# Reordered start-up DMA issue on the sync queue of the attention phase: batch 0's key-half copies and raw weight loads

A Trainium2 kernel in raw Bass, reviewed for correctness before it was run.

## The reference

~~~python
import numpy as np
import jax
import jax.numpy as jnp
def _softmax(x, axis=-1):
    return jax.nn.softmax(x, axis=axis)
def _gelu(x):
    return jax.nn.gelu(x, approximate=True)
def _silu(x):
    return jax.nn.silu(x)
def _sigmoid(x):
    return jax.nn.sigmoid(x)
def _layernorm(x, axis=-1, eps=1e-05):
    m = jnp.mean(x, axis=axis, keepdims=True)
    v = jnp.var(x, axis=axis, keepdims=True)
    return (x - m) / jnp.sqrt(v + eps)
def _scatter_add(tgt, idx, src, axis=0):
    return tgt.at[idx].add(src)
def _segment_sum(src, seg, n):
    return jax.ops.segment_sum(src, seg, n)
kernel_name = 'mk_seq_postln_d1_jaxref_r4_8599d7'
def setup_inputs(seed: int=0):
    np.random.seed(seed)
    _w = jnp.asarray
    def _L0_attn_setup():
        import jax, jax.numpy as jnp
        import numpy as np
        import math
        E = 256
        H = 64
        B = 4
        S = 512
        key = jax.random.key(seed)
        ks = jax.random.split(key, 9)
        x = jax.random.normal(ks[0], (B, S, E), dtype=jnp.float32)
        def he(k, fan_in, shape):
            return jax.random.normal(k, shape, dtype=jnp.float32) * jnp.sqrt(2.0 / fan_in)
        wq = he(ks[1], E, (E, H))
        bq = jnp.zeros((H,), jnp.float32)
        wk = he(ks[2], E, (E, H))
        bk = jnp.zeros((H,), jnp.float32)
        wv = he(ks[3], E, (E, H))
        bv = jnp.zeros((H,), jnp.float32)
        wo = he(ks[4], H, (H, E))
        bo = jnp.zeros((E,), jnp.float32)
        return {'x': x, 'wq': wq, 'bq': bq, 'wk': wk, 'bk': bk, 'wv': wv, 'bv': bv, 'wo': wo, 'bo': bo}
    _L0_attn_in = _L0_attn_setup()
    def _L0_ffn_setup():
        import jax, jax.numpy as jnp
        import numpy as np
        DIM = 256
        DEPTH = 2
        HEADS = 8
        DIM_HEAD = 64
        WINDOW = 128
        INNER = HEADS * DIM_HEAD
        HID = int(DIM * 4 * 2 / 3)
        B, N = (2, 2048)
        QK_SCALE = 8.0
        def shift_token(t):
            t1, t2 = jnp.split(t, 2, axis=-1)
            t2 = jnp.pad(t2, ((0, 0), (1, 0), (0, 0)))[:, :-1]
            return jnp.concatenate([t1, t2], axis=-1)
        def l2norm(t):
            return t / jnp.clip(jnp.linalg.norm(t, axis=-1, keepdims=True), 1e-12)
        def rotate_half(x):
            x1, x2 = jnp.split(x, 2, axis=-1)
            return jnp.concatenate([-x2, x1], axis=-1)
        def rotary_xpos(q, k):
            n = q.shape[-2]
            half_idx = jnp.arange(0, DIM_HEAD, 2, dtype=jnp.float32)
            inv_freq = 1.0 / 10000.0 ** (half_idx / DIM_HEAD)
            t = jnp.arange(n, dtype=jnp.float32)
            freqs = t[:, None] * inv_freq[None, :]
            freqs = jnp.concatenate([freqs, freqs], axis=-1)
            base = (half_idx + 0.4 * DIM_HEAD) / (1.4 * DIM_HEAD)
            power = (t - n // 2) / float(WINDOW // 2)
            scale = base[None, :] ** power[:, None]
            scale = jnp.concatenate([scale, scale], axis=-1)
            cos, sin = (jnp.cos(freqs), jnp.sin(freqs))
            q = q * cos * scale + rotate_half(q) * sin * scale
            k = k * cos / scale + rotate_half(k) * sin / scale
            return (q, k)
        def local_attention(q, k, v):
            b, h, n, d = q.shape
            w = n // WINDOW
            bq = q.reshape(b, h, w, WINDOW, d) * QK_SCALE
            bk = k.reshape(b, h, w, WINDOW, d)
            bv = v.reshape(b, h, w, WINDOW, d)
            def look_around(t):
                p = jnp.pad(t, ((0, 0), (0, 0), (1, 0), (0, 0), (0, 0)))
                return jnp.concatenate([p[:, :, :w], p[:, :, 1:]], axis=3)
            bk, bv = (look_around(bk), look_around(bv))
            bt = jnp.arange(n).reshape(w, WINDOW)
            btp = jnp.pad(bt, ((1, 0), (0, 0)), constant_values=-1)
            btk = jnp.concatenate([btp[:w], btp[1:]], axis=1)
            sim = jnp.einsum('bhwid,bhwjd->bhwij', bq, bk)
            i = bt[:, :, None]
            j = btk[:, None, :]
            mask = (i < j) | (i > j + WINDOW) | (j == -1)
            sim = jnp.where(mask, -jnp.finfo(sim.dtype).max, sim)
            attn = jax.nn.softmax(sim, axis=-1)
            out = jnp.einsum('bhwij,bhwjd->bhwid', attn, bv)
            return out.reshape(b, h, n, d)
        def _layer(x, wqkv, qs, ksc, wo, lg, lb, w1, b1, w2, b2):
            b, n, _ = x.shape
            h = shift_token(x)
            qkv = h @ wqkv
            q, k, v = jnp.split(qkv, 3, axis=-1)
            to_heads = lambda t: t.reshape(b, n, HEADS, DIM_HEAD).transpose(0, 2, 1, 3)
            q, k, v = (to_heads(q), to_heads(k), to_heads(v))
            q = l2norm(q) * qs
            k = l2norm(k) * ksc
            q, k = rotary_xpos(q, k)
            o = local_attention(q, k, v)
            o = o.transpose(0, 2, 1, 3).reshape(b, n, INNER)
            x = x + o @ wo
            h = shift_token(x)
            mu = h.mean(-1, keepdims=True)
            var = h.var(-1, keepdims=True)
            h = (h - mu) / jnp.sqrt(var + 1e-05) * lg + lb
            h = h @ w1 + b1
            a, g = jnp.split(h, 2, axis=-1)
            h = a * jax.nn.gelu(g, approximate=False)
            x = x + h @ w2 + b2
            return x
        key = jax.random.key(seed)
        ks = jax.random.split(key, 6)
        return {'x': jax.random.normal(ks[0], (B, N, DIM), jnp.float32), 'wqkv': jax.random.normal(ks[1], (DEPTH, DIM, 3 * INNER), jnp.float32) * 0.02, 'q_scale': jnp.ones((DEPTH, DIM_HEAD), jnp.float32), 'k_scale': jnp.ones((DEPTH, DIM_HEAD), jnp.float32), 'wo': jax.random.normal(ks[2], (DEPTH, INNER, DIM), jnp.float32) * 0.02, 'ln_g': jnp.ones((DEPTH, DIM), jnp.float32), 'ln_b': jnp.zeros((DEPTH, DIM), jnp.float32), 'w1': jax.random.normal(ks[3], (DEPTH, DIM, 2 * HID), jnp.float32) * 0.02, 'b1': jnp.zeros((DEPTH, 2 * HID), jnp.float32), 'w2': jax.random.normal(ks[4], (DEPTH, HID, DIM), jnp.float32) * 0.02, 'b2': jnp.zeros((DEPTH, DIM), jnp.float32)}
    _L0_ffn_in = _L0_ffn_setup()
    _d = {'L0_attn_x': _L0_attn_in['x'], 'L0_attn_wq': _L0_attn_in['wq'], 'L0_attn_bq': _L0_attn_in['bq'], 'L0_attn_wk': _L0_attn_in['wk'], 'L0_attn_bk': _L0_attn_in['bk'], 'L0_attn_wv': _L0_attn_in['wv'], 'L0_attn_bv': _L0_attn_in['bv'], 'L0_attn_wo': _L0_attn_in['wo'], 'L0_attn_bo': _L0_attn_in['bo'], 'L0_ffn_wqkv': _L0_ffn_in['wqkv'], 'L0_ffn_q_scale': _L0_ffn_in['q_scale'], 'L0_ffn_k_scale': _L0_ffn_in['k_scale'], 'L0_ffn_wo': _L0_ffn_in['wo'], 'L0_ffn_ln_g': _L0_ffn_in['ln_g'], 'L0_ffn_ln_b': _L0_ffn_in['ln_b'], 'L0_ffn_w1': _L0_ffn_in['w1'], 'L0_ffn_b1': _L0_ffn_in['b1'], 'L0_ffn_w2': _L0_ffn_in['w2'], 'L0_ffn_b2': _L0_ffn_in['b2']}
    _x0 = _d['L0_attn_x']
    _d['L0_attn_x'] = jax.random.normal(jax.random.fold_in(jax.random.key(seed), 1), (8, 1024, 256), dtype=_x0.dtype)
    del _x0
    return _d
def reference(L0_attn_x, L0_attn_wq, L0_attn_bq, L0_attn_wk, L0_attn_bk, L0_attn_wv, L0_attn_bv, L0_attn_wo, L0_attn_bo, L0_ffn_wqkv, L0_ffn_q_scale, L0_ffn_k_scale, L0_ffn_wo, L0_ffn_ln_g, L0_ffn_ln_b, L0_ffn_w1, L0_ffn_b1, L0_ffn_w2, L0_ffn_b2):
    def _L0_attn_ref(x, wq, bq, wk, bk, wv, bv, wo, bo):
        import jax, jax.numpy as jnp
        import numpy as np
        import math
        E = 256
        H = 64
        B = 4
        S = 512
        q = x @ wq + bq
        k = x @ wk + bk
        v = x @ wv + bv
        scale = 1.0 / math.sqrt(H)
        w = jnp.einsum('bqh,bkh->bqk', q, k) * scale
        seq = x.shape[1]
        mask = jnp.triu(jnp.ones((1, seq, seq), dtype=w.dtype), 1) * -100000000000.0
        w = w + mask
        w = jax.nn.softmax(w, axis=-1)
        z = jnp.einsum('bqk,bkh->bqh', w, v)
        z = z @ wo + bo
        return z
    def _L0_ffn_ref(x, wqkv, q_scale, k_scale, wo, ln_g, ln_b, w1, b1, w2, b2):
        import jax, jax.numpy as jnp
        import numpy as np
        DIM = 256
        DEPTH = 2
        HEADS = 8
        DIM_HEAD = 64
        WINDOW = 128
        INNER = HEADS * DIM_HEAD
        HID = int(DIM * 4 * 2 / 3)
        B, N = (2, 2048)
        QK_SCALE = 8.0
        def shift_token(t):
            t1, t2 = jnp.split(t, 2, axis=-1)
            t2 = jnp.pad(t2, ((0, 0), (1, 0), (0, 0)))[:, :-1]
            return jnp.concatenate([t1, t2], axis=-1)
        def l2norm(t):
            return t / jnp.clip(jnp.linalg.norm(t, axis=-1, keepdims=True), 1e-12)
        def rotate_half(x):
            x1, x2 = jnp.split(x, 2, axis=-1)
            return jnp.concatenate([-x2, x1], axis=-1)
        def rotary_xpos(q, k):
            n = q.shape[-2]
            half_idx = jnp.arange(0, DIM_HEAD, 2, dtype=jnp.float32)
            inv_freq = 1.0 / 10000.0 ** (half_idx / DIM_HEAD)
            t = jnp.arange(n, dtype=jnp.float32)
            freqs = t[:, None] * inv_freq[None, :]
            freqs = jnp.concatenate([freqs, freqs], axis=-1)
            base = (half_idx + 0.4 * DIM_HEAD) / (1.4 * DIM_HEAD)
            power = (t - n // 2) / float(WINDOW // 2)
            scale = base[None, :] ** power[:, None]
            scale = jnp.concatenate([scale, scale], axis=-1)
            cos, sin = (jnp.cos(freqs), jnp.sin(freqs))
            q = q * cos * scale + rotate_half(q) * sin * scale
            k = k * cos / scale + rotate_half(k) * sin / scale
            return (q, k)
        def local_attention(q, k, v):
            b, h, n, d = q.shape
            w = n // WINDOW
            bq = q.reshape(b, h, w, WINDOW, d) * QK_SCALE
            bk = k.reshape(b, h, w, WINDOW, d)
            bv = v.reshape(b, h, w, WINDOW, d)
            def look_around(t):
                p = jnp.pad(t, ((0, 0), (0, 0), (1, 0), (0, 0), (0, 0)))
                return jnp.concatenate([p[:, :, :w], p[:, :, 1:]], axis=3)
            bk, bv = (look_around(bk), look_around(bv))
            bt = jnp.arange(n).reshape(w, WINDOW)
            btp = jnp.pad(bt, ((1, 0), (0, 0)), constant_values=-1)
            btk = jnp.concatenate([btp[:w], btp[1:]], axis=1)
            sim = jnp.einsum('bhwid,bhwjd->bhwij', bq, bk)
            i = bt[:, :, None]
            j = btk[:, None, :]
            mask = (i < j) | (i > j + WINDOW) | (j == -1)
            sim = jnp.where(mask, -jnp.finfo(sim.dtype).max, sim)
            attn = jax.nn.softmax(sim, axis=-1)
            out = jnp.einsum('bhwij,bhwjd->bhwid', attn, bv)
            return out.reshape(b, h, n, d)
        def _layer(x, wqkv, qs, ksc, wo, lg, lb, w1, b1, w2, b2):
            b, n, _ = x.shape
            h = shift_token(x)
            qkv = h @ wqkv
            q, k, v = jnp.split(qkv, 3, axis=-1)
            to_heads = lambda t: t.reshape(b, n, HEADS, DIM_HEAD).transpose(0, 2, 1, 3)
            q, k, v = (to_heads(q), to_heads(k), to_heads(v))
            q = l2norm(q) * qs
            k = l2norm(k) * ksc
            q, k = rotary_xpos(q, k)
            o = local_attention(q, k, v)
            o = o.transpose(0, 2, 1, 3).reshape(b, n, INNER)
            x = x + o @ wo
            h = shift_token(x)
            mu = h.mean(-1, keepdims=True)
            var = h.var(-1, keepdims=True)
            h = (h - mu) / jnp.sqrt(var + 1e-05) * lg + lb
            h = h @ w1 + b1
            a, g = jnp.split(h, 2, axis=-1)
            h = a * jax.nn.gelu(g, approximate=False)
            x = x + h @ w2 + b2
            return x
        for l in range(DEPTH):
            x = _layer(x, wqkv[l], q_scale[l], k_scale[l], wo[l], ln_g[l], ln_b[l], w1[l], b1[l], w2[l], b2[l])
        return x
    x = L0_attn_x
    x = _layernorm(x + _L0_attn_ref(x, L0_attn_wq, L0_attn_bq, L0_attn_wk, L0_attn_bk, L0_attn_wv, L0_attn_bv, L0_attn_wo, L0_attn_bo), axis=-1)
    x = _layernorm(x + _L0_ffn_ref(x, L0_ffn_wqkv, L0_ffn_q_scale, L0_ffn_k_scale, L0_ffn_wo, L0_ffn_ln_g, L0_ffn_ln_b, L0_ffn_w1, L0_ffn_b1, L0_ffn_w2, L0_ffn_b2), axis=-1)
    return x
_drawn_inputs = setup_inputs
def setup_inputs(seed=0):
    import zlib
    import numpy as np
    out = dict(_drawn_inputs(seed))
    spreads = {'L0_attn_bq': (0.0, 0.1),
     'L0_attn_bk': (0.0, 0.8),
     'L0_attn_bv': (0.0, 0.1),
     'L0_attn_bo': (0.0, 0.1),
     'L0_ffn_q_scale': (1.0, 0.6),
     'L0_ffn_k_scale': (1.0, 0.6),
     'L0_ffn_ln_g': (1.0, 0.6),
     'L0_ffn_ln_b': (0.0, 0.8),
     'L0_ffn_b1': (0.0, 0.8),
     'L0_ffn_b2': (0.0, 0.1)}
    factors = {}
    for name, (base, spread) in spreads.items():
        noise = np.random.default_rng([zlib.crc32(name.encode()), seed]).standard_normal(out[name].shape)
        drawn = base * np.exp(spread * noise) if base else spread * noise
        out[name] = jnp.asarray(drawn.astype(out[name].dtype))
    for name, factor in factors.items():
        out[name] = (out[name] * factor).astype(out[name].dtype)
    return out
~~~

## The kernel before

This version passed the check below.

Parts that the change does not touch are left out, as marked.

~~~python
from contextlib import ExitStack
import concourse.bass as bass
from concourse import mybir
ALU = mybir.AluOpType
ACT = mybir.ActivationFunctionType
AX = mybir.AxisListType
F32 = mybir.dt.float32
F32R = mybir.dt.float32r
P = 128
B = 8
S = 1024
NW = S // P
E = 256
KE = E // P
D = 64
H = 8
INNER = H * D
DEPTH = 2
HID = E * 4 * 2 // 3
HF = HID // P
HR = HID - HF * P
W1C = 2 * HF + 1
GR = 64
EPS = 1e-5
NORM_FLOOR = 1e-24
BIG = 3e38
MASK1 = 1e11
MASK2 = 1e24
O_QKV, O_WO = 0, KE * 3 * INNER
O_W1 = O_WO + (INNER // P) * E
O_W2 = O_W1 + KE * W1C * P
NWC = O_W2 + (HF + 1) * E
WCH = DEPTH * NWC // B
WPART = WCH // 4
QKV_PARTS = 8
TABW = NW * 4 * D
ROWS = S + 1
PB1 = W1C
NPAR = E + 2 * KE + PB1
def post_norm_block(nc, x, wqk, wv, wo0, bqk, bvo, w_all, b2, par, tab_base, tab_scale, masks, cmask, eye, zrow, out):
    x_d = nc.dram_tensor("x_rows", [(DEPTH * B) * ROWS, E], F32).ap()
    mid_d = nc.dram_tensor("mid_rows", [B * ROWS, P], F32).ap()
    wh_d = nc.dram_tensor("w_high", [P, DEPTH * NWC], F32).ap()
    wl_d = nc.dram_tensor("w_low", [P, DEPTH * NWC], F32).ap()
    tab_d = nc.dram_tensor("rope_tables", [P, TABW], F32).ap()
    with ExitStack() as ctx:
        def sb(name, shape, dt=F32):
            return ctx.enter_context(nc.sbuf_tensor(name, shape, dt))
        shared = dict(
            ident=sb("ident", [P, P]), mask=sb("mask", [P, 2, 2 * P]), b2_s=sb("b2_rows", [P, DEPTH, E]),
            par_s=sb("columns", [P, DEPTH, 2 * KE + W1C]), rope=sb("rope_tab", [P, NW, 4, D]),
            wq_h=sb("wqkv_h", [P, O_WO], F32R), wq_l=sb("wqkv_l", [P, O_WO], F32R))
        attention_phase(nc, x, wqk, wv, wo0, bqk, bvo, w_all, b2, par, tab_base, tab_scale, masks, cmask, eye, zrow,
                        x_d, mid_d, wh_d, wl_d, tab_d, shared)
        layers_phase(nc, x_d, mid_d, wh_d, wl_d, tab_d, out, shared)
def need(engine, semaphore, value):
    if not isinstance(value, int) or value > 0:
        engine.wait_ge(semaphore, value)
def three_pass(pe, out, lhs, rhs, start, stop):
    (lh, ll), (rh, rl) = lhs, rhs
    pe.matmul(out, lh, rh, start=start, stop=False)
    pe.matmul(out, lh, rl, start=False, stop=False)
    return pe.matmul(out, ll, rh, start=False, stop=stop)
def attention_phase(nc, x, wqk, wv, wo0, bqk, bvo, w_all, b2, par, tab_base, tab_scale, masks, cmask, eye, zrow,
                    x_d, mid_d, wh_d, wl_d, tab_d, shared):
    with ExitStack() as ctx:
        def sb(name, shape, dt=F32):
            return ctx.enter_context(nc.sbuf_tensor(name, shape, dt))
        def ps(name, shape):
            return ctx.enter_context(nc.psum_tensor(name, shape, F32))
        def sem(name):
            return ctx.enter_context(nc.semaphore(name))
        x_nat = sb("a_x", [P, 2, NW, E])
        x_bo = sb("a_x_plus_bo", [P, 4, E])
        xT = sb("a_xT", [P, KE, S])
        q_hl = sb("a_q_high_low", [P, 2, S], F32R)
        k_h, k_l = sb("a_k_high_twice", [P, 2, S], F32R), sb("a_k_low_twice", [P, 2, S], F32R)
        v = sb("a_v", [P, 2, NW, D])
        prob = sb("a_prob", [P, 4, S])
        pT = sb("a_pT", [P, 2, NW, P])
        zT = sb("a_zT", [P, 2, P])
        y = sb("a_y", [P, 4, E])
        x1 = sb("a_x1", [P, 2, E])
        raw = sb("a_wraw", [P, WCH])
        raw_h, raw_l = sb("a_wraw_h", [P, WCH], F32R), sb("a_wraw_l", [P, WCH], F32R)
        wqk_s, wv_s, wo_s = sb("a_wqk", [P, KE, P]), sb("a_wv", [P, KE, D]), sb("a_wo_twice", [P, E])
        bqk_s = sb("a_bqk", [P, 1])
        bvo_s = sb("a_bvo", [P, D + E])
        cm = sb("a_cmask", [P, S])
        ident, rope = shared["ident"], shared["rope"]
        tab = sb("a_tab", [P, NW, 4 * D])
        tsc = sb("a_tsc", [P, DEPTH, 4 * D])
        tab1 = sb("a_tab_layer1", [P, NW, 4 * D])
        low = sb("a_low", [P, NW])
        rsum, rinv = sb("a_rsum", [P, NW]), sb("a_rinv", [P, NW])
        stats = sb("a_stats", [P, NW, 6])
        mv = sb("a_mv", [P, NW, 2])
        ve, rstd = sb("a_var_eps", [P, NW]), sb("a_rstd", [P, NW])
        half = sb("a_half", [P, 2])
        score = [ps("a_scoreA", [P, S]), ps("a_scoreB", [P, S])]
        turn = [ps("a_turn0", [P, 512]), ps("a_turn1", [P, 512])]
        pz = ps("a_pz", [P, 512])
        py = ps("a_py", [P, 512])
        x_in = [[sem(f"a_x_in{n}_{m}") for m in range(2)] for n in range(NW // 2)]
        ident_in, w_in, consts_in, tab_in = (sem(f"a_{n}_in") for n in ("ident", "w", "consts", "tab"))
        raw_in = [sem(f"a_raw_in{n}") for n in range(4)]
        shared_in, qkv_in = sem("a_shared_in"), sem("a_wqkv_in")
        x1_out = [sem("a_x1_out0"), sem("a_x1_out1")]
        w_out = [sem(f"a_w_out{n}") for n in range(4)]
        tab_out, zero_out = sem("a_tab_out"), sem("a_zero_out")
        s_half, s_tab, s_wq, s_bq = sem("a_half_set"), sem("a_tab_done"), sem("a_wq_scaled"), sem("a_bq_scaled")
        s_rawh, s_rawl = sem("a_raw_h_done"), sem("a_raw_l_done")
        p_xT, xT_done = sem("a_x_turned"), sem("a_xT_done")
        p_qk, qh_done, ql_done = sem("a_qk_product"), sem("a_q_h_done"), sem("a_q_l_done")
        kh_done, kl_done = sem("a_k_h_done"), sem("a_k_l_done")
        kh_twice, kl_twice = [sem("a_k_h_twice0"), sem("a_k_h_twice1")], [sem("a_k_l_twice0"), sem("a_k_l_twice1")]
        p_v, v_done = sem("a_v_product"), sem("a_v_done")
        p_s, s_low, s_exp = sem("a_score_done"), sem("a_low_done"), sem("a_exp_done")
        p_pT, pT_done = sem("a_p_turned"), sem("a_pT_done")
        p_z, s_rinv, zT_done = sem("a_z_product"), sem("a_rinv_done"), sem("a_zT_done")
        p_y, y_done, xbo_done = sem("a_y_product"), sem("a_y_done"), sem("a_xbo_done")
        s_mv, s_ve, s_rstd, x1_done = sem("a_mv_done"), sem("a_vareps_done"), sem("a_rstd_done"), sem("a_x1_done")
        block = ctx.enter_context(nc.Block())
        pieces_of = [(j + 4) // 4 for j in range(NW)]
        pieces_until = [sum(pieces_of[:j]) for j in range(NW + 1)]
        PIECES = pieces_until[NW]
        LAST = 3
        def all_batches(step):
            for s in range(B + LAST):
                step(lambda lag: s - lag if 0 <= s - lag < B else None)
        def exists(b):
            return b is not None
        @block.sync
        def _(sp):
            def load_x(b, n):
                if exists(b):
                    need(sp, p_xT, 4 * (b - 2) + n + 1)
                    need(sp, xbo_done, NW * (b - 2) + 2 * n + 2)
                    sp.dma_start(x_nat[:, b % 2, 2 * n:2 * n + 2],
                                 x[b * S + 2 * n * P:b * S + (2 * n + 2) * P, :].rearrange("(t p) e -> p t e", p=P))\
                        .then_inc(x_in[n][b % 2], 16)
            def k_high_again(b, n):
                if exists(b):
                    c = slice(n * 512, (n + 1) * 512)
                    sp.wait_ge(kh_done, 2 * b + n + 1)
                    need(sp, p_s, NW * (b - 1))
                    sp.dma_start(k_h[0:D, b % 2, c].bitcast(F32), k_h[D:P, b % 2, c].bitcast(F32)).then_inc(kh_twice[n], 16)
            def k_low_again(b, n):
                if exists(b):
                    c = slice(n * 512, (n + 1) * 512)
                    sp.wait_ge(kl_done, 2 * b + n + 1)
                    sp.dma_start(k_l[0:D, b % 2, c].bitcast(F32), k_l[D:P, b % 2, c].bitcast(F32)).then_inc(kl_twice[n], 16)
            def load_raw(b, n):
                if exists(b):
                    need(sp, s_rawl, 4 * (b - 1) + n + 1)
                    c = slice(n * WPART, (n + 1) * WPART)
                    sp.dma_start(raw[:, c], w_all[:, b * WCH + n * WPART:b * WCH + (n + 1) * WPART]).then_inc(raw_in[n], 16)
            def store_split(b, n):
                if exists(b):
                    at, c = b * WCH + n * WPART, slice(n * WPART, (n + 1) * WPART)
                    sp.wait_ge(s_rawl, 4 * b + n + 1)
                    sp.dma_start(wh_d[:, at:at + WPART], raw_h[:, c].bitcast(F32)).then_inc(w_out[n], 16)
                    sp.dma_start(wl_d[:, at:at + WPART], raw_l[:, c].bitcast(F32)).then_inc(w_out[n], 16)
            def store_x1(b, j):
                if exists(b):
                    sp.wait_ge(x1_done, NW * b + j + 1)
                    row = b * ROWS + 1 + j * P
                    sp.dma_start(x_d[row:row + P, :], x1[:, j % 2]).then_inc(x1_out[j % 2], 16)
            def load_qkv(b, n):
                if b is not None and b >= B - 2:
                    n += 4 * (b - (B - 2))
                    if n == 0:
                        for m in range(4):
                            sp.wait_ge(w_out[m], 32 * (B // 2))
                    c = slice(n * O_WO // QKV_PARTS, (n + 1) * O_WO // QKV_PARTS)
                    sp.dma_start(shared["wq_h"][:, c].bitcast(F32), wh_d[:, c]).then_inc(qkv_in, 16)
                    sp.dma_start(shared["wq_l"][:, c].bitcast(F32), wl_d[:, c]).then_inc(qkv_in, 16)
            sp.dma_start(ident[:], eye).then_inc(ident_in, 16)
            for n in range(NW // 2):
                load_x(0, n)
            sp.dma_start(wqk_s[:], wqk).then_inc(w_in, 16)
            sp.dma_start(bqk_s[:], bqk).then_inc(w_in, 16)
            sp.dma_start(wv_s[:], wv).then_inc(w_in, 16)
            sp.dma_start(bvo_s[:], bvo.partition_broadcast(P)).then_inc(consts_in, 16)
            sp.dma_start(cm[:], cmask).then_inc(consts_in, 16)
            for side in range(2):
                sp.dma_start(wo_s[side * D:(side + 1) * D], wo0).then_inc(consts_in, 16)
            load_x(1, 0)
            load_x(1, 1)
            for n in range(4):
                load_raw(0, n)
            load_x(1, 2)
            load_x(1, 3)
            sp.dma_start(tab[:], tab_base).then_inc(tab_in, 16)
            for layer in range(DEPTH):
                sp.dma_start(tsc[:, layer], tab_scale[layer].partition_broadcast(P)).then_inc(tab_in, 16)
            sp.dma_start(shared["mask"][:], masks).then_inc(shared_in, 16)
            sp.dma_start(shared["par_s"][:], par).then_inc(shared_in, 16)
            for layer in range(DEPTH):
                sp.dma_start(shared["b2_s"][:, layer], b2[layer].partition_broadcast(P)).then_inc(shared_in, 16)
            sp.dma_start(x_d.rearrange("(b r) e -> b r e", r=ROWS)[:, 0, :], zrow).then_inc(zero_out, 16)
            sp.dma_start(mid_d.rearrange("(b r) e -> b r e", r=ROWS)[:, 0, :], zrow[0:B, 0:P]).then_inc(zero_out, 16)
            def step(at):
                if at(1) not in (0, 1):
                    load_x(at(1), 0)
                if at(1) not in (0, 1):
                    load_x(at(1), 1)
                if at(1) not in (0,):
                    load_raw(at(1), 0)
                if at(1) not in (0, 1):
                    load_x(at(1), 2)
                if at(1) not in (0, 1):
                    load_x(at(1), 3)
                store_x1(at(2), 0)
                store_x1(at(2), 1)
                if at(1) not in (0,):
                    load_raw(at(1), 1)
                store_x1(at(2), 2)
                store_x1(at(2), 3)
                k_high_again(at(1), 0)
                if at(1) not in (0,):
                    load_raw(at(1), 2)
                if at(1) not in (0,):
                    load_raw(at(1), 3)
                k_low_again(at(1), 0)
                k_low_again(at(1), 1)
                store_split(at(1), 0)
                load_qkv(at(1), 0)
                k_high_again(at(1), 1)
                store_x1(at(2), 4)
                store_x1(at(2), 5)
                store_x1(at(2), 6)
                store_x1(at(2), 7)
                store_split(at(1), 1)
                load_qkv(at(1), 1)
                store_split(at(1), 2)
                load_qkv(at(1), 2)
                store_split(at(1), 3)
                load_qkv(at(1), 3)
            all_batches(step)
            sp.wait_ge(s_tab, DEPTH * NW)
            sp.dma_start(tab_d, tab1[:]).then_inc(tab_out, 16)
            for j in range(2):
                sp.wait_ge(x1_out[j], 16 * B * NW // 2)
            for n in range(4):
                sp.wait_ge(w_out[n], 32 * B)
            sp.wait_ge(tab_out, 16)
            sp.wait_ge(zero_out, 32)
            sp.wait_ge(shared_in, 16 * (2 + DEPTH))
            sp.wait_ge(qkv_in, 32 * QKV_PARTS)
        @block.gpsimd
        def _(pool):
            pool.memset(half[:], -0.5).then_inc(s_half, 1)
            pool.wait_ge(s_half, 1)
            pool.wait_ge(consts_in, 64)
            def x_plus_bo(b, j):
                if exists(b):
                    if j % 2 == 0:
                        pool.wait_ge(x_in[j // 2][b % 2], 16 * (b // 2 + 1))
                    need(pool, y_done, NW * b + j - 3)
                    pool.tensor_tensor(x_bo[:, j % 4], x_nat[:, b % 2, j], bvo_s[:, D:D + E], ALU.add).then_inc(xbo_done, 1)
            def inverse_std(b, m):
                if exists(b):
                    pool.wait_ge(s_ve, 4 * b + m + 1)
                    pool.tensor_tensor(rstd[:, 2 * m:2 * m + 2], ve[:, 2 * m:2 * m + 2], half[:], ALU.pow).then_inc(s_rstd, 1)
            def raw_low(b, n):
                if exists(b):
                    c = slice(n * WPART, (n + 1) * WPART)
                    pool.wait_ge(s_rawh, 4 * b + n + 1)
                    need(pool, w_out[n], 32 * b)
                    pool.tensor_tensor(raw_l[:, c], raw[:, c], raw_h[:, c].bitcast(F32), ALU.subtract).then_inc(s_rawl, 1)
            def rope_table(b, n):
                if exists(b):
                    layer, window = divmod(2 * b + n, NW)
                    if b == 0 and n == 0:
                        pool.wait_ge(tab_in, 16 * (1 + DEPTH))
                    to = rope[:, window].rearrange("p c d -> p (c d)") if layer == 0 else tab1[:, window]
                    pool.tensor_tensor(to, tab[:, window], tsc[:, layer], ALU.mult).then_inc(s_tab, 1)
            def step(at):
                rope_table(at(2), 1)
                x_plus_bo(at(1), 2)
                inverse_std(at(2), 2)
                x_plus_bo(at(1), 3)
                inverse_std(at(2), 3)
                x_plus_bo(at(1), 4)
                raw_low(at(1), 1)
                raw_low(at(1), 2)
                raw_low(at(1), 3)
                rope_table(at(1), 0)
                x_plus_bo(at(1), 5)
                inverse_std(at(1), 0)
                inverse_std(at(1), 1)
                x_plus_bo(at(1), 6)
                x_plus_bo(at(1), 7)
                x_plus_bo(at(0), 0)
                x_plus_bo(at(0), 1)
                raw_low(at(0), 0)
            all_batches(step)
        @block.scalar
        def _(act):
            def x_out(b, n, bank):
                if exists(b):
                    act.wait_ge(p_xT, 4 * b + n + 1)
                    need(act, p_qk, 2 * (b - 1) + n // 2 + 1)
                    need(act, p_v, 2 * (b - 1) + n // 2 + 1)
                    act.activation(xT[:, :, n * 256:(n + 1) * 256], bank[:].rearrange("p (k t) -> p k t", k=KE),
                                   ACT.Copy).then_inc(xT_done, 1)
            def q_high(b, n, bank):
                if exists(b):
                    if b == 0 and n == 0:
                        act.wait_ge(s_bq, 1)
                    act.wait_ge(p_qk, 2 * b + n + 1)
                    need(act, p_s, NW * (b - 1))
                    act.activation(q_hl[0:D, b % 2, n * 512:(n + 1) * 512], bank[0:D], ACT.Identity,
                                   bias=bqk_s[0:D, 0:1]).then_inc(qh_done, 1)
            def k_high(b, n, bank):
                if exists(b):
                    act.wait_ge(p_qk, 2 * b + n + 1)
                    need(act, p_s, NW * (b - 1))
                    act.activation(k_h[D:P, b % 2, n * 512:(n + 1) * 512], bank[D:P], ACT.Identity,
                                   bias=bqk_s[D:P, 0:1]).then_inc(kh_done, 1)
            def exponential(b, j):
                if exists(b):
                    nk = (j + 1) * P
                    act.wait_ge(s_low, NW * b + j + 1)
                    act.activation(prob[:, j % 4, 0:nk], prob[:, j % 4, 0:nk], ACT.Exp,
                                   bias=low[:, j:j + 1], scale=-1.0, accum_out=rsum[:, j:j + 1]).then_inc(s_exp, 1)
            def probs_out(b, j, n, bank):
                if exists(b):
                    c0, c1 = 4 * n, min(4 * n + 4, j + 1)
                    act.wait_ge(p_pT, PIECES * b + pieces_until[j] + n + 1)
                    need(act, p_z, NW * b + j - 1)
                    act.activation(pT[:, j % 2, c0:c1, :], bank[:, 0:(c1 - c0) * P].rearrange("p (c t) -> p c t", t=P),
                                   ACT.Copy).then_inc(pT_done, 1)
            def raw_high(b, n):
                if exists(b):
                    c = slice(n * WPART, (n + 1) * WPART)
                    act.wait_ge(raw_in[n], 16 * (b + 1))
                    need(act, w_out[n], 32 * b)
                    act.activation(raw_h[:, c], raw[:, c], ACT.Copy).then_inc(s_rawh, 1)
            def step(at):
                exponential(at(2), 3)
                probs_out(at(2), 2, 0, turn[0])
                exponential(at(2), 4)
                probs_out(at(2), 3, 0, turn[0])
                exponential(at(2), 5)
                probs_out(at(2), 4, 0, turn[1])
                probs_out(at(2), 4, 1, turn[0])
                exponential(at(2), 6)
                probs_out(at(2), 5, 0, turn[1])
                probs_out(at(2), 5, 1, turn[0])
                exponential(at(2), 7)
                probs_out(at(2), 6, 0, turn[0])
                probs_out(at(2), 6, 1, turn[1])
                probs_out(at(2), 7, 0, turn[0])
                probs_out(at(2), 7, 1, turn[1])
                x_out(at(1), 0, turn[0])
                x_out(at(1), 1, turn[1])
                x_out(at(1), 2, turn[0])
                q_high(at(1), 0, turn[1])
                k_high(at(1), 0, turn[1])
                x_out(at(1), 3, turn[0])
                raw_high(at(1), 0)
                q_high(at(1), 1, turn[0])
                k_high(at(1), 1, turn[0])
                exponential(at(1), 0)
                raw_high(at(1), 1)
                exponential(at(1), 1)
                raw_high(at(1), 2)
                probs_out(at(1), 0, 0, turn[0])
                probs_out(at(1), 1, 0, turn[0])
                exponential(at(1), 2)
                raw_high(at(1), 3)
            all_batches(step)
        @block.vector
        def _(dve):
            dve.wait_ge(w_in, 48)
            dve.tensor_scalar(wqk_s[:, :, 0:D], wqk_s[:, :, 0:D], -float(D) ** -0.5, None, ALU.mult).then_inc(s_wq, 1)
            dve.tensor_scalar(bqk_s[0:D], bqk_s[0:D], -float(D) ** -0.5, None, ALU.mult).then_inc(s_bq, 1)
            dve.wait_ge(s_bq, 1)
            dve.wait_ge(consts_in, 64)
            def q_low(b, n, bank):
                if exists(b):
                    c = slice(n * 512, (n + 1) * 512)
                    dve.wait_ge(qh_done, 2 * b + n + 1)
                    dve.scalar_tensor_tensor(q_hl[D:P, b % 2, c], bank[0:D], bqk_s[0:D, 0:1],
                                             q_hl[0:D, b % 2, c].bitcast(F32), ALU.add, ALU.subtract).then_inc(ql_done, 1)
            def k_low(b, n, bank):
                if exists(b):
                    c = slice(n * 512, (n + 1) * 512)
                    dve.wait_ge(kh_done, 2 * b + n + 1)
                    dve.scalar_tensor_tensor(k_l[D:P, b % 2, c], bank[D:P], bqk_s[D:P, 0:1],
                                             k_h[D:P, b % 2, c].bitcast(F32), ALU.add, ALU.subtract).then_inc(kl_done, 1)
            def v_out(b, n, bank):
                if exists(b):
                    dve.wait_ge(p_v, 2 * b + n + 1)
                    need(dve, p_z, NW * (b - 1))
                    dve.tensor_tensor(v[:, b % 2, 4 * n:4 * n + 4], bank[:, 0:4 * D].rearrange("p (t d) -> p t d", d=D),
                                      bvo_s[:, 0:D].unsqueeze(1).to_broadcast([P, 4, D]), ALU.add).then_inc(v_done, 1)
            def least(b, j):
                if exists(b):
                    nk = (j + 1) * P
                    dve.wait_ge(p_s, NW * b + j + 1)
                    need(dve, p_pT, PIECES * b + pieces_until[j - 3] if j >= 4 else PIECES * (b - 1) + pieces_until[j + 5])
                    dve.tensor_tensor_reduce(prob[:, j % 4, 0:nk], score[j % 2][:, 0:nk], cm[:, S - nk:S],
                                             1.0, BIG, ALU.add, ALU.min, low[:, j:j + 1]).then_inc(s_low, 1)
            def inverse_sum(b, j):
                if exists(b):
                    dve.wait_ge(s_exp, NW * b + j + 1)
                    dve.reciprocal(rinv[:, j:j + 1], rsum[:, j:j + 1]).then_inc(s_rinv, 1)
            def z_out(b, j):
                if exists(b):
                    rows = D if j == 0 else P
                    dve.wait_ge(p_z, NW * b + j + 1)
                    need(dve, p_y, NW * b + j - 1)
                    dve.tensor_copy(zT[0:rows, j % 2], pz[0:rows, 0:P]).then_inc(zT_done, 1)
            def y_sum(b, j):
                if exists(b):
                    dve.wait_ge(p_y, NW * b + j + 1)
                    dve.wait_ge(xbo_done, NW * b + j + 1)
                    dve.wait_ge(s_rinv, NW * b + j + 1)
                    dve.scalar_tensor_tensor(y[:, j % 4], py[:, 0:E], rinv[:, j:j + 1], x_bo[:, j % 4],
                                             ALU.mult, ALU.add).then_inc(y_done, 1)
            def statistics(b, j):
                if exists(b):
                    dve.wait_ge(y_done, NW * b + j + 1)
                    dve.bn_stats(stats[:, j], y[:, j % 4])
                    dve.drain()
                    dve.bn_aggr(mv[:, j], stats[:, j]).then_inc(s_mv, 1)
# ... lines 430 to 682 left out
TILES = DEPTH * B * NW
LAYER = B * NW
TAIL = 10
class Step:
# ... lines 687 to 694 left out
    def pair(self, lag):
        first = self.tile(2 * lag)
# ... lines 697 to 703 left out
def layers_phase(nc, x_d, mid_d, wh_d, wl_d, tab_d, out, shared):
    with ExitStack() as ctx:
        def sb(name, shape, dt=F32):
            return ctx.enter_context(nc.sbuf_tensor(name, shape, dt))
        def ps(name, shape):
            return ctx.enter_context(nc.psum_tensor(name, shape, F32))
        def sem(name):
            return ctx.enter_context(nc.semaphore(name))
# ... lines 712 to 798 left out
        def _(sp):
# ... lines 800 to 834 left out
            def load_x(t):
                if not t:
                    return
                row = t.batch * ROWS + 1 + t.window * P
# ... lines 839 to 867 left out
            def store_x(e):
                if not e:
                    return
                n = e.slot(2)
# ... lines 872 to 879 left out
            def step(st_):
                T, Q = st_.tile, st_.pair
# ... lines 882 to 907 left out
        def _(pool):
# ... lines 909 to 966 left out
            def step(st_):
                T, Q = st_.tile, st_.pair
# ... lines 969 to 994 left out
        def _(act):
# ... lines 996 to 1068 left out
            def step(st_):
                T, Q = st_.tile, st_.pair
# ... lines 1071 to 1123 left out
        def _(dve):
# ... lines 1125 to 1274 left out
            def step(st_):
                T, Q = st_.tile, st_.pair
# ... lines 1277 to 1354 left out
        def _(pe):
# ... lines 1356 to 1360 left out
            def arrived(name, tile):
                if tile.is_number(LAYER) or tile.is_number(0) and name not in ("q", "k", "v"):
                    times = tile.layer + (name not in ("q", "k", "v"))
                    pe.wait_ge(w_in[name], (64 if name == "w2" else 32) * times)
            def turn_x(u):
# ... lines 1366 to 1407 left out
            def scores(a, group):
                if not a:
                    return
                if group == 0:
# ... lines 1412 to 1485 left out
            def step(st_):
                T, Q = st_.tile, st_.pair
# ... lines 1488 to 1587 left out
def kernel(**inputs):
# ... lines 1589 to 1616 left out
    angle = np.tile((pos[:, None] * inv_freq[None, :]).astype(f), (1, 2)).astype(np.float64)
    base = ((half_idx + f(0.4 * D)) / f(1.4 * D)).astype(f).astype(np.float64)
    power = ((pos - S // 2) / f(P // 2)).astype(np.float64)
    decay = np.tile(base[None, :] ** power[:, None], (1, 2))
# ... lines 1621 to 1648 left out
    t = {n[3:]: nc.dram_tensor(n, v.shape, F32, kind="ExternalInput").ap() for n, v in arrays.items()}
    out = nc.dram_tensor("out_rows", (B * S, E), F32, kind="ExternalOutput").ap()
# ... lines 1651 to 1654 left out
~~~

## The change

The sync engine issues its DMAs in program order, so in the first batch the small SBUF-to-SBUF copies that duplicate K's high and low parts sat behind the raw weight pieces, tables, masks and parameter loads. The change moves batch 0's four copies into the prologue and threads batch 0's four raw weight loads between them, so the first scores can start sooner. Batch 1's remaining activations are loaded ahead of the weights, and the steady-state step skips the copies for batch 0 because they are already issued. Later batches keep their old order.

~~~diff
--- before.py
+++ after.py
@@ -186,12 +186,18 @@
             for side in range(2):
                 sp.dma_start(wo_s[side * D:(side + 1) * D], wo0).then_inc(consts_in, 16)
             load_x(1, 0)
             load_x(1, 1)
-            for n in range(4):
-                load_raw(0, n)
             load_x(1, 2)
             load_x(1, 3)
+            k_high_again(0, 0)
+            load_raw(0, 0)
+            k_low_again(0, 0)
+            k_low_again(0, 1)
+            load_raw(0, 1)
+            k_high_again(0, 1)
+            load_raw(0, 2)
+            load_raw(0, 3)
             sp.dma_start(tab[:], tab_base).then_inc(tab_in, 16)
             for layer in range(DEPTH):
                 sp.dma_start(tsc[:, layer], tab_scale[layer].partition_broadcast(P)).then_inc(tab_in, 16)
             sp.dma_start(shared["mask"][:], masks).then_inc(shared_in, 16)
@@ -216,18 +222,22 @@
                 if at(1) not in (0,):
                     load_raw(at(1), 1)
                 store_x1(at(2), 2)
                 store_x1(at(2), 3)
-                k_high_again(at(1), 0)
+                if at(1) not in (0,):
+                    k_high_again(at(1), 0)
                 if at(1) not in (0,):
                     load_raw(at(1), 2)
                 if at(1) not in (0,):
                     load_raw(at(1), 3)
-                k_low_again(at(1), 0)
-                k_low_again(at(1), 1)
+                if at(1) not in (0,):
+                    k_low_again(at(1), 0)
+                if at(1) not in (0,):
+                    k_low_again(at(1), 1)
                 store_split(at(1), 0)
                 load_qkv(at(1), 0)
-                k_high_again(at(1), 1)
+                if at(1) not in (0,):
+                    k_high_again(at(1), 1)
                 store_x1(at(2), 4)
                 store_x1(at(2), 5)
                 store_x1(at(2), 6)
                 store_x1(at(2), 7)
~~~

## The check

The check is the build for the chip, then a run in the instruction-level simulator with its race detector on. The run must end, and the outputs must be finite and agree with the reference within bounds. The ways it can end:

A. it passes
B. a data race: two accesses to the same memory (SBUF, PSUM or DRAM) that nothing orders, a PSUM bank conflict among them
C. a semaphore race: a wait that different increments can meet, or an increment or clear that is not ordered with a wait and can change what the wait sees
D. deadlock or hang: instructions wait on each other for ever, whether the build finds the cycle, the simulator stops, or the run times out
E. NaN or inf turns up in an output or on the way
F. wrong values: finite, but they differ from the reference by more than the check allows
G. a read of memory that was never written or still holds another tile's data, or an access out of bounds
H. the build refuses the kernel: no space, an operand or instruction that the hardware rules do not allow, or a check of the builder such as low-precision accumulation
I. the chip stops the program with an error

## The review, before the run

Only the sync stream changes. No address, shape, dtype or compute instruction differs, so the risks are a cycle through the in-order queue, a miscounted semaphore, and an ordering that the old position supplied by accident.

**Cycle through the queue (largest risk).** The prologue now blocks on compute before it issues further loads.
- `k_high_again(0, 0)` waits for `kh_done` ≥ 1. On ScalarE, `k_high(0, 0)` follows three `x_out` calls and `q_high(0, 0)`. These need x, ident, wqk, bqk and, through VectorE's `w_in` wait of 48, wv, all issued earlier. VectorE's opening `consts_in` wait of 64 is covered by `bvo`, `cmask` and two `wo0` loads, also earlier.
- ScalarE then reaches `raw_high(at(1), 0)`, which needs `raw_in[0]`. `load_raw(0, 0)` follows only the `kh_done` ≥ 1 wait, so it is issued in time.
- `k_low_again(0, 0)` needs `kl_done` ≥ 1, which depends on `kh_done` ≥ 1.
- `k_low_again(0, 1)` needs `kl_done` ≥ 2, hence `kh_done` ≥ 2. `k_high(0, 1)` sits after `raw_high(0, 0)` but before `raw_high(0, 1)`, so `raw_in[0]` alone is enough.
- `load_raw(0, 1)` then releases `raw_high(0, 1)`. `k_high_again(0, 1)` is already satisfied, and `load_raw(0, 2)` and `load_raw(0, 3)` follow.

**GpSimd.** It stalls in its first step at `raw_low(at(0), 0)` until `s_rawh` ≥ 1. Nothing on the path to either K half needs GpSimd beyond that point: `xbo_done` feeds `y_sum` and loads of batches from 2 on. `rope_table(0, 0)` waits for `tab_in`, now later, but it stands after `raw_low(0, 3)`, whose load precedes the table loads.

**Least trusted: the VectorE and TensorE order, which is not shown.** A cycle would need `k_low(0, 1)` to stand behind something that needs `raw_high(0, 1)` or later, such as `inverse_sum(0, 1)` or `z_out(0, 0)`.
- The second QK product is in `turn[0]`, as `k_high(at(1), 1, turn[0])` shows. The first turned probabilities also use `turn[0]`, per `probs_out(at(1), 0, 0, turn[0])`.
- TensorE must therefore see that bank drained by `k_low(0, 1)` before the transpose that `z_out(0, 0)` depends on. That excludes `z_out` and everything after it.
- `least(0, 0)` and `least(0, 1)` could stand earlier harmlessly. They need scores from the first K half, whose copies are issued ahead of the `kl_done` ≥ 2 wait.
- `inverse_sum(0, 0)` would also be harmless, because `exponential(0, 0)` precedes `raw_high(0, 1)`. An odd placement of `inverse_sum(0, 1)` would hang.

**Counts.** Each moved copy runs once for batch 0, and the guards `if at(1) not in (0,)` remove exactly the old ones. `None` passes the guard and is stopped by `exists`. `kh_twice[n]` and `kl_twice[n]` still gain 16 per batch, 128 over eight. `raw_in[n]` gains the same, since the batch 0 `load_raw` guards were already there. No copy is doubled or lost.

**Prologue waits.** For batch 0, `need(sp, p_s, NW * (b - 1))` is -8 and is skipped. `load_raw(0, n)` computes at most 0. `load_x(1, 3)` computes 0 for both its waits. No early call waits on a later batch.

**Races.** The copies read rows `D:P` only after `kh_done` or `kl_done`. They write rows `0:D`, which nothing has used yet in batch 0, and the consumers still have the same completion semaphores. `raw` is first written by these loads and read only after `raw_in[n]`. The zero-row stores touch row 0 of each batch, while `store_x1` starts at row 1. `shared_in`, `zero_out` and `qkv_in` are still drained at the end of the block.

**Uninitialised reads and numerics.** Each source is written before its semaphore rises. Arithmetic and buffers are untouched, so values should equal those of the passing version.

**Space and build.** No allocation changes, and both helpers are defined above their new calls.

Chances: A 93%, B 1.5%, C 0.5%, D 3.5%, E 0.2%, F 0.5%, G 0.4%, H 0.3%, I 0.1%.
Forecast: A.

## The result

The version passed the check. It also gave the right result on a Trainium2 chip.

## An earlier try

An earlier version of this change deadlocked:

~~~text
DeadlockException: Deadlock detected!
simulate(): machine quiescent with 40 timeline(s) still parked — deadlock:
  core 0 I-1604: parked on SemWait { wait: SyncWait { sync_type: semaphore, id: 135, ant_name: Some("a_q_h_done"), wait_mode: sem_ge_imm, wait_value: Some(2), wait_reg: None }, receive_overhead_ns: 7 }
  core 0 I-1606: parked on DeviceAcquire { device: Engine { engine: DVE, component: WAIT_STAGE }, role: OTHER, parts: DeviceParts { mask: 65535, mode: 0 } }
  core 0 I-1608: parked on DeviceAcquire { device: Engine { engine: DVE, component: WAIT_STAGE }, role: OTHER, parts: DeviceParts { mask: 65535, mode: 0 } }
  core 0 I-1610: parked on DeviceAcquire { device: Engine { engine: DVE, component: WAIT_STAGE }, role: OTHER, parts: DeviceParts { mask: 65535, mode: 0 } }
  core 0 I-1612: parked on DeviceAcquire { device: Engine { engine: DVE, component: WAIT_STAGE }, role: OTHER, parts: DeviceParts { mask: 65535, mode: 0 } }
  core 0 I-1614: parked on DeviceAcquire { device: Engine { engine: DVE, component: WAIT_STAGE }, role: OTHER, parts: DeviceParts { mask: 65535, mode: 0 } }
[cut]
~~~

From that version to this one:

~~~diff
--- before.py
+++ after.py
@@ -184,23 +184,25 @@
             sp.dma_start(bvo_s[:], bvo.partition_broadcast(P)).then_inc(consts_in, 16)
             sp.dma_start(cm[:], cmask).then_inc(consts_in, 16)
             for side in range(2):
                 sp.dma_start(wo_s[side * D:(side + 1) * D], wo0).then_inc(consts_in, 16)
             load_x(1, 0)
             load_x(1, 1)
             load_x(1, 2)
             load_x(1, 3)
             k_high_again(0, 0)
+            load_raw(0, 0)
             k_low_again(0, 0)
             k_low_again(0, 1)
+            load_raw(0, 1)
             k_high_again(0, 1)
-            for n in range(4):
-                load_raw(0, n)
+            load_raw(0, 2)
+            load_raw(0, 3)
             sp.dma_start(tab[:], tab_base).then_inc(tab_in, 16)
             for layer in range(DEPTH):
                 sp.dma_start(tsc[:, layer], tab_scale[layer].partition_broadcast(P)).then_inc(tab_in, 16)
             sp.dma_start(shared["mask"][:], masks).then_inc(shared_in, 16)
             sp.dma_start(shared["par_s"][:], par).then_inc(shared_in, 16)
             for layer in range(DEPTH):
                 sp.dma_start(shared["b2_s"][:, layer], b2[layer].partition_broadcast(P)).then_inc(shared_in, 16)
             sp.dma_start(x_d.rearrange("(b r) e -> b r e", r=ROWS)[:, 0, :], zrow).then_inc(zero_out, 16)
             sp.dma_start(mid_d.rearrange("(b r) e -> b r e", r=ROWS)[:, 0, :], zrow[0:B, 0:P]).then_inc(zero_out, 16)
~~~

## Which parts matter

Each of these was run through the same check:

- the change without its part at lines 190 to 194 (from `for n in range(4):`) of the kernel before: deadlocked ("DeadlockException: Deadlock detected! / simulate(): machine quiescent with 36 timeline(s) still parked — deadlock: /   core 0 I-1600: parked on SemWait { wait: SyncWait { sync_type: semaphore, id: 145, ant_name: Some("a_score_done"), wait_mode: sem_ge_imm, wait_value: Some(1), wait_reg: None }, receive_overhead_ns: 7 }")
- the change without its part at lines 220 to 220 (from `k_high_again(at(1), 0)`) of the kernel before: failed with a data race ("RaceCondition: Single-core race (core 0) / WRITE(a_k_high_twice) without proper synchronization with prior op READ(a_k_high_twice) which is PE instruction #29, but this WRITE is only synchronized with PE instructions through #20. The current op is SDMA packets on HWDGE queue of SP (qSPDynamicHW) engines 0,1,2,3,4,5,6,7,8,9,10,11,12,13,14,15 (#33 on engine 0). / Prior Instruction I-3057 :  PE Matmult wait:S[a_k_l_twice0]>=16 out=[dt.float32@a_scoreA_set:[[1024, 128], [1, 128]]] in=[dt.float32r@a_k_high_twice_set:[[2048, 128], [1, 128]], dt.float32r@a_q_hi")
- the change without its part at lines 225 to 229 (from `k_low_again(at(1), 0)`) of the kernel before: failed with a data race ("RaceCondition: Single-core race (core 0) / WRITE(a_k_low_twice) without proper synchronization with prior op READ(a_k_low_twice) which is PE instruction #30, but this WRITE is only synchronized with PE instructions through #20. The current op is SDMA packets on HWDGE queue of SP (qSPDynamicHW) engines 0,1,2,3,4,5,6,7,8,9,10,11,12,13,14,15 (#33 on engine 0). / Prior Instruction I-3062 :  PE Matmult out=[dt.float32@a_scoreA_set:[[1024, 128], [1, 128]]] in=[dt.float32r@a_k_low_twice_set:[[2048, 128], [1, 128]], dt.float32r@a_q_high_low_set:[[2048, 128], [1,")

## Why

**The queue and ScalarE's raw split.** This is the riskiest place, because the prologue now blocks on compute before its loads are all issued. The relevant part of ScalarE's order for batch 0 is:
- `k_high(at(1), 0, turn[1])`
- `raw_high(at(1), 0)`
- `q_high(at(1), 1, turn[0])`
- `k_high(at(1), 1, turn[0])`
- `raw_high(at(1), 1)`, later

`raw_high` opens with `act.wait_ge(raw_in[n], 16 * (b + 1))`. The second halves of Q and K therefore stand behind raw piece 0, although they use none of its data.

The earlier try had all four copies ahead of every `load_raw`.
- On the sync queue, `k_low_again(0, 1)`, which waits for `kl_done` ≥ 2, stood before `load_raw(0, 0)`.
- On ScalarE, `raw_high(0, 0)` stood before `q_high(0, 1)` and `k_high(0, 1)`.
- On VectorE, `k_low(0, 1)` needs `kh_done` ≥ 2.

So the sync engine waited for VectorE, VectorE for ScalarE, and ScalarE for a load still behind the sync engine's own wait. The message shows `a_q_h_done` parked at 2, which matches the wait in `q_low(0, 1)` (2·0 + 1 + 1); the next printed entries are parked on VectorE's (DVE's) wait stage. ScalarE's and sync's own waits are not in the printed part; they follow from the code.

This version issues `load_raw(0, 0)` right after `k_high_again(0, 0)`, whose `kh_done` ≥ 1 comes before any `raw_high`. Raw piece 0 then arrives, `k_high(0, 1)` runs, and `k_low_again(0, 1)` is released. By then `kh_done` is 2, so `k_high_again(0, 1)` does not block.

The necessary step is that `load_raw(0, 0)` precedes `k_low_again(0, 1)`. By the listed order, `load_raw(0, 1)` could stand on either side of `k_high_again(0, 1)`, because `raw_high(0, 1)` comes after `k_high(0, 1)`. That was not run separately.

**The copies must be issued once, not zero times.** With the prologue part left out but the guards kept, batch 0's copies are never issued, so `kh_twice` and `kl_twice` get no increment for batch 0. That run stopped on `a_score_done` ≥ 1, which is the wait in `least(0, 0)`: no first score was ever produced.

**Nor twice.** The guards do more than keep counts. For batch 0, `need(sp, p_s, NW * (b - 1))` has the value -8 and emits no wait, and `kh_done` has long been reached. A second `k_high_again(0, 0)` in the step would rewrite rows `0:D` with nothing ordering it after TensorE's batch 0 reads; even in a later batch the `p_s` wait covers the slot's previous user, not the batch's own reads. Leaving out the guard at line 220 gave exactly that race on `a_k_high_twice`.

`k_low_again` has no `p_s` wait in any batch. From batch 2 on it is ordered through `kl_done`, then `kh_done`, then the `p_s` wait in `k_high`: `NW * (b - 1)` scores cover every batch through b − 2, the last user of that slot. None of these waits covers a batch's own reads, so a repeat for batch 0 is unordered, and leaving out the guards at lines 225 to 229 gave the race on `a_k_low_twice`. That run covers three guards, and the guard on `k_high_again(at(1), 1)` alone was not run. A doubled copy would also put its semaphore 16 ahead for all later batches; both runs stopped at the race first.

**First-use writes.** The prologue copies need no wait on TensorE, because they are the first writes to rows `0:D` of slot 0. Their sources are guarded by `kh_done` and `kl_done`.

**Not settled.** No timing is shown, so whether the first scores start sooner is open. The rest of VectorE's and all of TensorE's attention order is not printed; the passing run shows that it forms no cycle with the new queue order.

## On a chip

The simulator pass alone leaves open how the DMA engines' completions spread on the real chip; the DMA page of the Trainium skill says only the full 16 means that all data has landed, and the shown waits on `raw_in`, `w_in` and `consts_in` are for the full count of the DMAs issued on them by then. Here a Trainium2 run also gave the right result, which supports correctness but says nothing about speed.

## The review in hindsight

The forecast was right. The deciding step was "`k_high(0, 1)` sits after `raw_high(0, 0)` but before `raw_high(0, 1)`, so `raw_in[0]` alone is enough", together with the note that `load_raw(0, 0)` follows only the `kh_done` ≥ 1 wait. That is the dependency the earlier try violated, found by reading ScalarE's step list against the sync prologue.

The doubt about VectorE's unseen order was fairly marked. The earlier try narrows it: with no raw piece loaded at all, the run still parked at the wait of `q_low(0, 1)`, so VectorE evidently reached that point without any raw data.

One thing was left thin. The guards were checked only as a matter of counts, and the skipped wait of -8 was listed as harmless. No wait in either helper orders a second issue for batch 0 after that batch's own reads, so it would have been an unordered write, as both runs without guards showed.

## What to carry to other kernels

When a DMA that waits on compute is moved forward in an in-order queue, list every load now behind it, then read the order of each engine on the chain to the awaited value for anything that waits on such a load before that value is produced, even if the data are unrelated. When work is hoisted out of a loop, confirm that the loop's copy is skipped for exactly that trip. A missing issue starved the consumer here, and a repeated one raced, because no wait ordered it after that trip's own reads.
